# A change to a kernel

A Trainium2 kernel in raw Bass. Each change is traced through the code before it is run; then its result is given, and at the end why.

## The inputs

From the reference program:

~~~python
kernel_name = 'mk_gnn_ffn_d1_gnn_r8_44c12b'
~~~

The reference program's inputs, by name, type and shape:

~~~text
x: float32 [6250, 256]
src: int32 [106250]
dst: int32 [106250]
edge_type_400: int32 [106250]
L0_gnn_rel1: float32 [400, 256]
L0_gnn_W_in1: float32 [256, 256]
L0_gnn_W_out1: float32 [256, 256]
L0_gnn_W_loop1: float32 [256, 256]
L0_gnn_b1: float32 [256]
L0_gnn_rel2: float32 [400, 256]
L0_gnn_W_in2: float32 [256, 256]
L0_gnn_W_out2: float32 [256, 256]
L0_gnn_W_loop2: float32 [256, 256]
L0_gnn_b2: float32 [256]
L0_gnn_res: float32 [1]
L0_gnn_mu_w: float32 [256, 256]
L0_gnn_mu_b: float32 [256]
L0_ffn_Wr: float32 [256, 8]
L0_ffn_br: float32 [8]
L0_ffn_W1: float32 [8, 256, 512]
L0_ffn_b1: float32 [8, 512]
L0_ffn_W2: float32 [8, 512, 256]
L0_ffn_b2: float32 [8, 256]
L0_ffn_gamma: float32 [256]
L0_ffn_beta: float32 [256]
~~~

## The kernel

This version passes the check below. Parts that the changes do not touch are left out, as marked.

~~~python
from contextlib import ExitStack
import concourse.bass as bass
from concourse import mybir
ALU = mybir.AluOpType
ACT = mybir.ActivationFunctionType
F32 = mybir.dt.float32
I32 = mybir.dt.int32
U32 = mybir.dt.uint32
F32R = mybir.dt.float32r
AX_X = mybir.AxisListType.X
ds = bass.ds
P = 128
NODES, DIM = 6250, 256
DC = DIM // P
# ... lines 15 to 20 stand in the diff
RING = 16
GROUPS_IN_RING = RING // GROUP
TILES_HALF = -(-HALF // (P * RING)) * RING
TILES = 2 * TILES_HALF
GROUPS = TILES // GROUP
STEPS = TILES // RING
WIN = 80
# ... lines 28 to 30 left out
WINDOWS = -(-NODES // WIN)
ACC_W = NODES_PAD
assert NODES - 1 + WIN <= ACC_W
# ... lines 34 to 41 left out
HID = 512
HC = HID // P
EXPERTS = 8
TOP = 2
EPS = 1e-5
DEEP = 4
BUFS = 4
CAPACITY = float(-(-NODES * 5 // (4 * EXPERTS)))
def wait_past(eng, sem, value):
    if not isinstance(value, int) or value > 0:
        eng.wait_ge(sem, value)
def wait_apart(eng, sem, value, passed):
    if not isinstance(value, int) or value > 0:
        eng.wait_ge(sem, value)
        eng.sem_inc(passed, 1)
def over_chunks(eng, *stages, ring=2, deep=None):
    unroll = deep or ring
    def turn(c, step, q):
        for lag, stage in stages:
            if not isinstance(c, int) or 0 <= c - lag < CHUNKS:
# ... lines 62 to 69 left out
    with eng.Fori(apart, CHUNKS // unroll) as i:
        for q in range(unroll):
            turn(unroll * i + q, i, q)
    for c in range(CHUNKS // unroll * unroll, CHUNKS + last):
        turn(c, c // unroll, c % unroll)
class Scope:
# ... lines 76 to 82 left out
    def sb(self, name, shape, dt=F32):
        return self.ctx.enter_context(self.nc.sbuf_tensor(f"{self.name}_{name}", shape, dt))
    def ps(self, name, shape, dt=F32):
        return self.ctx.enter_context(self.nc.psum_tensor(f"{self.name}_{name}", shape, dt))
# ... lines 87 to 94 stand in the diff
    return pe.matmul(out, a[0], b[0], start=False, stop=last)
def phase_setup(nc, K, x, dst_tiles, src_tiles, res, emb, emb_t, types):
    with ExitStack() as ctx:
# ... lines 98 to 101 left out
        real = s.sb("real", [P, TILES])
# ... lines 103 to 112 left out
        e_t = s.sb("e_t", [P, BUFS, DC, CHUNK])
        stats = s.sb("stats", [P, BUFS, 2, 6])
        mv = s.sb("mv", [P, BUFS, 2, 2])
        rstd = s.sb("rstd", [P, BUFS, 2])
        tr = [s.ps(f"tr{b}", [P, DC, CHUNK]) for b in range(BUFS)]
# ... lines 118 to 127 left out
        mv_done = s.sem("mv_done")
        rstd_done = s.sem("rstd_done")
# ... lines 130 to 132 left out
        stored = [s.sem(f"stored{b}") for b in range(BUFS)]
# ... lines 134 to 136 left out
        def _(sp):
            sp.dma_start(dst_i[:], dst_tiles).then_inc(dst_in, 16)
            sp.dma_start(types_i[0:TYPE_ROWS], types.rearrange("(p k) -> p k", p=TYPE_ROWS)).then_inc(types_in, 16)
            sp.dma_start(K["res"][:], res.partition_broadcast(P)).then_inc(res_in, 16)
            sp.dma_start(K["src"][:], src_tiles).then_inc(src_in, 16)
            def load(c, b, n):
                wait_past(sp, emb_done, c + 1 - BUFS)
                sp.dma_start(x_rows[:, b], rows_of(x, c)).then_inc(x_in[b], 16)
            def store(c, b, n):
                sp.wait_ge(emb_done, c + 1)
                sp.dma_start(rows_of(emb, c), e_rows[:, b]).then_inc(stored[b], 16)
                sp.wait_ge(copied, c + 1)
                sp.dma_start(emb_t[ds(c, 1)].rearrange("o p f -> p (o f)"),
                             e_t[:, b].rearrange("p k n -> p (k n)")).then_inc(stored[b], 16)
# ... lines 151 to 153 left out
            for b in range(BUFS):
                sp.wait_ge(stored[b], 32 * -(-(CHUNKS - b) // BUFS))
        @block.gpsimd
        def _(pool):
# ... lines 158 to 161 left out
            pool.memset(K["minus_half"][:], -0.5).then_inc(consts, 1)
            pool.memset(K["eps"][:], EPS).then_inc(consts, 1)
# ... lines 164 to 175 left out
            def inverse_deviation(c, b, n):
                pool.wait_ge(mv_done, 2 * c + 2)
                wait_past(pool, emb_done, c + 1 - BUFS)
                pool.tensor_tensor(rstd[:, b], mv[:, b, :, 1], K["eps"][:], ALU.add).then_inc(rstd_done, 1)
                pool.wait_ge(rstd_done, 2 * c + 1)
                pool.tensor_tensor(rstd[:, b], rstd[:, b], K["minus_half"][:, 0:2], ALU.pow).then_inc(rstd_done, 1)
            over_chunks(pool, (0, inverse_deviation), ring=BUFS)
        @block.vector
        def _(dve):
# ... lines 185 to 204 left out
            def normalize(c, b, n):
# ... lines 206 to 208 left out
                for j in range(2):
                    ins = dve.tensor_scalar(e_rows[:, b, j], x_rows[:, b, j], mv[:, b, j, 0:1],
# ... lines 211 to 245 left out
            def copy(c, b, n):
                act.wait_ge(tr_done, c + 1)
                wait_past(act, stored[b], 32 * n)
                act.copy(e_t[:, b], tr[b][:]).then_inc(copied, 1)
# ... lines 250 to 272 left out
def phase_edges(nc, K, layer, nodes, rel):
    first = layer == 0
    with ExitStack() as ctx:
# ... lines 276 to 447 left out
        def _(pe):
# ... lines 449 to 492 left out
            def long():
                def sum_window(q):
                    for k in range(DC):
                        for part in (m_hi, m_lo):
                            for t in range(GROUP):
                                ins = pe.matmul(sums_t[0][:, k, :], part[:, q % 2, t, k * P:(k + 1) * P],
                                                sel_at(q, t, WIN), start=(part is m_hi and t == 0),
                                                stop=(part is m_lo and t == GROUP - 1))
                    if first:
                        for t in range(GROUP):
                            ins = pe.matmul(sums_t[0][:, DC, :], K["ones_r"][:], sel_at(q, t, WIN),
# ... lines 504 to 519 left out
def phase_dense(nc, K, layer, prev_t, next_t, next_rows, W_in, W_out, W_loop, b, tail=None):
    first = layer == 0
    with ExitStack() as ctx:
# ... lines 523 to 526 left out
        h_t = work[:, 0].rearrange("p b (k n) -> p b k n", k=DC)
        rows = work[:, 1].rearrange("p b (j d) -> p b j d", j=2)
        w = [s.sb(f"w{k}", [P, n_mat, DC, DIM], F32R) for k in range(2)]
        b_sb = s.sb("b", [P, DC])
        prev = s.sb("prev", [P, DEEP, DC, CHUNK])
        prev_parts = [s.sb(f"prev{k}", [P, 2, DC, CHUNK], F32R) for k in range(2)]
        scaled = [s.sb(f"scaled{k}", [P, 2, 2, DC, CHUNK], F32R) for k in range(2)]
        lin = [s.ps(f"lin{k}", [P, DC, CHUNK]) for k in range(2)]
        tr = [s.ps(f"tr{k}", [P, 2, DIM]) for k in range(2)]
        own = lin if first else [s.ps(f"own{k}", [P, DC, CHUNK]) for k in range(2)]
# ... lines 537 to 546 left out
        h_done = s.sem("h_done")
        tr_done = s.sem("tr_done")
        rows_done = s.sem("rows_done")
        rows_out = [s.sem(f"rows_out{k}") for k in range(2)]
# ... lines 551 to 555 left out
        else:
            x, mu_w, mu_b, x2_dram, xl_dram, Wr, br = tail
            route_in = s.sem("route_in")
            mub_sb = s.sb("mu_b", [P, DIM])
            xb = s.sb("xb", [P, DEEP, 2, DIM])
            x2 = xb
            h_parts = [s.sb(f"h{k}", [P, 2, DC, CHUNK], F32R) for k in range(2)]
            h_hi = s.sem("h_hi")
            h_lo = s.sem("h_lo")
            stats = s.sb("stats", [P, 2, 2, 6])
            mv = s.sb("mv", [P, 2, 2, 2])
            rstd = s.sb("rstd", [P, 2, 2])
            mu = [s.ps(f"mu{k}", [P, 2, DIM]) for k in range(2)]
            var = s.sb("var", [P, 2, 2])
            var_done = s.sem("var_done")
            minus_mean = s.sb("minus_mean", [P, 2, 2])
            x_in = [s.sem(f"x_in{k}") for k in range(DEEP)]
            normed = s.sem("normed")
            combined = s.sem("combined")
            centred = s.sem("centred")
            xb_done = s.sem("xb_done")
            mu_done = s.sem("mu_done")
            x2_done = s.sem("x2_done")
            stats_done = s.sem("stats_done")
            mv_done = s.sem("mv_done")
            rstd_done = s.sem("rstd_done")
            cols = K["zeros"][:].rearrange("p n k -> p (n k)").rearrange("p (k n) -> p k n", k=DC)
            cols_done = s.sem("cols_done")
            cols_hi = s.sem("cols_hi")
            cols_lo = s.sem("cols_lo")
            x2_out = [s.sem(f"x2_out{k}") for k in range(DEEP)]
        passed = s.sem("passed")
        act_passed = s.sem("act_passed")
# ... lines 589 to 591 left out
        def degrees(c):
            return K["deg"][:, ds(c * CHUNK, CHUNK)]
        def part(k, c):
            return K["ln_parts"][:, k, ds(c, 1)].rearrange("p o k n -> p (o k) n")
        def copies(c):
            return DC * (c + 1) + (DC if isinstance(c, int) and (c + 1) * CHUNK > NODES else 0)
        block = ctx.enter_context(nc.Block())
        def low_part(eng, h, c, b):
            eng.wait_ge(scaled_hi, 2 * c + h + 1)
            wait_past(eng, lin_done, c - 1)
            eng.tensor_tensor(scaled[1][:, b, h], sums(h, c).rearrange("p n k -> p k n"),
                              scaled[0][:, b, h].bitcast(F32), ALU.subtract).then_inc(scaled_lo[h], 1)
        @block.sync
        def _(sp):
            matrices = (W_in, W_out, W_loop) if first else (W_in, W_out, W_loop, mu_w)
# ... lines 607 to 611 left out
            if not first:
                sp.dma_start(mub_sb[:], mu_b.partition_broadcast(P)).then_inc(w_in, 16)
                sp.dma_start(K["wr"][:], Wr.rearrange("(c p) e -> p c e", p=P)).then_inc(route_in, 16)
                sp.dma_start(K["br"][:], br.partition_broadcast(P)).then_inc(route_in, 16)
            def load(c, b, n, d, m):
                wait_past(sp, h_done, c + 1 - DEEP)
                sp.dma_start(prev[:, d].rearrange("p k n -> p (k n)"),
                             prev_t[ds(c, 1)].rearrange("o p f -> p (o f)")).then_inc(prev_in[d], 16)
            def load_x(c, b, n, d, m):
                wait_apart(sp, rows_done, c + 1 - DEEP, sp_passed)
                wait_past(sp, x2_out[d], 16 * m)
                sp.dma_start(xb[:, d], rows_of(x, c)).then_inc(x_in[d], 16)
            def store_t(c, b, n, d, m):
                sp.wait_ge(h_done, c + 1)
                sp.dma_start(next_t[ds(c, 1)].rearrange("o p f -> p (o f)"),
                             h_t[:, b].rearrange("p k n -> p (k n)")).then_inc(t_out[b], 16)
            def store_rows(c, b, n, d, m):
                sp.wait_ge(rows_done, c + 1)
# ... lines 630 to 638 stand in the diff
                over_chunks(sp, (0, load), (2, load_x), (5, store_x2), deep=DEEP)
            if not first:
                sp.wait_ge(route_in, 32)
            for k in range(2):
                times = (CHUNKS + 1 - k) // 2
                sp.wait_ge(rows_out[k], 16 * times)
                if first:
                    sp.wait_ge(t_out[k], 16 * times)
            if not first:
                for d in range(DEEP):
                    sp.wait_ge(x2_out[d], 16 * -(-(CHUNKS - d) // DEEP))
        @block.gpsimd
        def _(pool):
            def previous_low(c, b, n, d, m):
                pool.wait_ge(prev_hi, c + 1)
                wait_past(pool, lin_done, c - 1)
                pool.tensor_tensor(prev_parts[1][:, b], prev[:, d], prev_parts[0][:, b].bitcast(F32),
                                   ALU.subtract).then_inc(prev_lo, 1)
            def scaled_low(c, b, n, d, m):
                low_part(pool, 1, c, b)
            if first:
                over_chunks(pool, (1, scaled_low), (1, previous_low), deep=DEEP)
                return
            pool.wait_ge(w_in, 16 * (n_mat + 2))
# ... lines 663 to 671 stand in the diff
                                   ALU.add).then_inc(xb_done, 1)
# ... lines 673 to 684 stand in the diff
        def _(dve):
            if first:
                dve.tensor_scalar(K["deg"][:], K["deg"][:], 1.0, None, ALU.max).then_inc(clamped, 1)
                dve.wait_ge(clamped, 1)
            def scale(c, b, n, d, m):
                if first:
                    dve.reciprocal(degrees(c), degrees(c)).then_inc(normed, 1)
                    dve.wait_ge(normed, c + 1)
                for h in range(2):
                    dve.tensor_tensor(sums(h, c), sums(h, c), degrees(c).unsqueeze(2).to_broadcast([P, CHUNK, DC]),
                                      ALU.mult).then_inc(scaled_done, 1)
            def scaled_low(c, b, n, d, m):
                low_part(dve, 0, c, b)
                if not first:
                    low_part(dve, 1, c, b)
# ... lines 700 to 727 stand in the diff
                    dve.tensor_tensor(w[1][:].rearrange("p a c m -> p (a c m)"), w_raw,
                                      w[0][:].rearrange("p a c m -> p (a c m)").bitcast(F32),
                                      ALU.subtract).then_inc(w_split, 1)
            if first:
# ... lines 732 to 736 left out
        def _(pe):
            pe.wait_ge(w_split, 2)
            def linear(c, b, n, d, m):
                pe.wait_ge(prev_lo, c + 1)
                for h in range(2):
                    pe.wait_ge(scaled_lo[h], c + 1)
                if first:
# ... lines 744 to 764 stand in the diff
                ins.then_inc(tr_done, 1)
# ... lines 766 to 772 stand in the diff
                ins.then_inc(mu_done, 1)
            def to_columns(c, b, n, d, m):
# ... lines 775 to 781 stand in the diff
            if first:
                over_chunks(pe, (0, linear), (1, to_rows), deep=DEEP)
# ... lines 784 to 786 left out
        def _(act):
            def first_high(c, *place):
                if isinstance(c, int) and c == 0:
                    if first:
                        scaled_high(c, *place)
                    act.wait_ge(w_in, 16 * (n_mat + (1 if first else 2)))
                    act.copy(w[0][:].rearrange("p a c m -> p (a c m)"), w_raw).then_inc(w_split, 1)
            def previous_high(c, b, n, d, m):
                act.wait_ge(prev_in[d], 16 * (m + 1))
                wait_past(act, lin_done, c - 1)
                act.copy(prev_parts[0][:, b], prev[:, d]).then_inc(prev_hi, 1)
            def scaled_high(c, b, n, d, m):
                if not first:
                    wait_past(act, lin_done, c - 1)
                for h in range(2):
                    if first:
                        wait_apart(act, scaled_done, 2 * c + h + 1, act_passed)
                    act.copy(scaled[0][:, b, h], sums(h, c).rearrange("p n k -> p k n")).then_inc(scaled_hi, 1)
            def later_high(c, *place):
                if not isinstance(c, int) or c > 0:
                    scaled_high(c, *place)
# ... lines 808 to 819 stand in the diff
            def clear(c, b, n, d, m):
                for h in range(2):
                    wait_apart(act, scaled_lo[h], c + 1, act_passed)
                    act.copy(K["acc"][:, ds(h * ACC_W + c * CHUNK, CHUNK), :], K["zeros"][:]).then_inc(cleared, 1)
            def tanh(c, b, n, d, m):
                if first:
                    act.wait_ge(lin_done, c + 1)
                    wait_past(act, tr_done, c - 1)
# ... lines 828 to 851 stand in the diff
            else:
                over_chunks(act, (2, tanh), (0, previous_high), (2, h_high), (0, scaled_high), (0, first_high),
                            (4, normalize), (6, copy_columns), deep=DEEP)
def phase_ffn(nc, K, x2_dram, xl_dram, W1, b1, W2, b2, gamma, beta, out):
    with ExitStack() as ctx:
        s = Scope(nc, ctx, "ffn")
        U = TOP * HC
        area = K["in_deg"][:]
        used = 0
        def carve(*shape, part):
# ... lines 862 to 865 left out
            at = part[:, used:used + size]
            used += size
            names = " ".join("abc"[:len(shape)])
            return at.rearrange(f"p ({names}) -> p {names}", **dict(zip("abc", shape[:-1])))
        w1 = [carve(TOP, DC, HID, part=area) for _ in range(2)]
        w2 = [carve(TOP, HC, DIM, part=area), s.sb("w2_lo", [P, TOP, HC, DIM], F32R)[:]]
        mean_b = s.sb("mean_b", [P, DC, P])[:]
        work = s.sb("work", [P, TOP * (HC * DIM + DC * HID)])[:]
        used = 0
        w2_raw = carve(TOP, HC, DIM, part=work)
        w1_raw = carve(TOP, DC, HID, part=work)
        used = 0
        y = carve(2, 2, DIM, part=work)
        o = carve(2, 2, DIM, part=work)
        full = carve(2, U // 2, CHUNK, part=work)
        hid = [s.sb(f"hid{k}", [P, 2, U, CHUNK], F32R) for k in range(2)]
        b2_sb = s.sb("b2", [P, TOP, DIM])
        affine = s.sb("affine", [P, 3, DIM])
        xl = s.sb("xl", [P, 2, 2, DIM])
        x2 = s.sb("x2", [P, 2, 2, DIM])
        b1_sb = s.sb("b1", [P, TOP, HC])
        mean = s.sb("mean", [P, DC])
        lg = s.sb("lg", [P, EXPERTS])
        ex = s.sb("ex", [P, EXPERTS])
        rw = s.sb("rw", [P, EXPERTS])
        cap = s.sb("cap", [P, EXPERTS])
        one = s.sb("one", [P, 8])
# ... lines 893 to 898 stand in the diff
        up = [s.ps(f"up{k}", [P, 512]) for k in range(4)]
        down = [s.ps(f"down{k}", [P, 2, DIM]) for k in range(2)]
        route = s.ps("route", [P, 512])
        small_in = s.sem("small_in")
        routed = s.sem("routed")
        mean_ready = s.sem("mean_ready")
# ... lines 905 to 910 stand in the diff
        w1_hi = s.sem("w1_hi")
        w1_lo = s.sem("w1_lo")
# ... lines 913 to 915 left out
        rows_in = [s.sem(f"rows_in{k}") for k in range(2)]
        biased = s.sem("biased")
        up_done = s.sem("up_done")
        gelu_done = s.sem("gelu_done")
        hid_hi = s.sem("hid_hi")
        hid_lo = s.sem("hid_lo")
        down_done = s.sem("down_done")
        y_done = s.sem("y_done")
        stats_done = s.sem("stats_done")
        mv_done = s.sem("mv_done")
        rstd_done = s.sem("rstd_done")
        z_done = s.sem("z_done")
        g_done = s.sem("g_done")
# ... lines 929 to 934 stand in the diff
            sp.dma_start(affine[:, 0], gamma.partition_broadcast(P)).then_inc(small_in, 16)
            sp.dma_start(affine[:, 1], beta.partition_broadcast(P)).then_inc(small_in, 16)
            sp.wait_ge(top_ready, 1)
            chosen = [sp.value_load(top_i[0:1, k:k + 1], min_val=0, max_val=EXPERTS - 1) for k in range(TOP)]
            for k, e in enumerate(chosen):
                sp.dma_start(w1_raw[:, k], W1[ds(e, 1)].rearrange("o (c p) f -> p (o c) f", p=P)).then_inc(w1_in[k], 16)
                sp.dma_start(b1_sb[:, k], b1[ds(e, 1)].rearrange("o (c p) -> p (o c)", p=P),
                             allow_slow_non_contiguous=True).then_inc(b1_in, 16)
            for k, e in enumerate(chosen):
                sp.dma_start(w2_raw[:, k], W2[ds(e, 1)].rearrange("o (c p) d -> p (o c) d", p=P)).then_inc(experts_in, 16)
# ... lines 945 to 955 stand in the diff
        @block.gpsimd
        def _(pool):
            pool.wait_ge(small_in, 32)
# ... lines 959 to 974 stand in the diff
            links = 0
            def link(ins):
                nonlocal links
                links += 1
# ... lines 979 to 988 stand in the diff
                dve.wait_ge(exp_done, turn)
                link(dve.tensor_reduce(one[:, 1:2], ex[:], AX_X, ALU.add))
                link(dve.reciprocal(one[:, 2:3], one[:, 1:2]))
                link(dve.tensor_scalar(rw[:], ex[:], one[:, 2:3], None, ALU.mult))
# ... lines 993 to 1000 stand in the diff
            dve.tensor_tensor(lg[:, 0:1], top[:, 1:2], top[:, 0:1], ALU.subtract).then_inc(shifted, 1)
            dve.wait_ge(exp_done, 3)
            link(dve.tensor_scalar(one[:, 3:4], ex[:, 0:1], 1.0, None, ALU.add))
# ... lines 1004 to 1011 stand in the diff
            dve.tensor_scalar(affine[:, 2], b2_sb[:, 0], w_top[:, 0:1], None, ALU.mult).then_inc(weighted, 1)
            dve.wait_ge(weighted, 3)
            dve.scalar_tensor_tensor(affine[:, 2], b2_sb[:, 1], w_top[:, 1:2], affine[:, 2], ALU.mult,
                                     ALU.add).then_inc(weighted, 1)
            def w2_low(c, *place):
                if isinstance(c, int) and c == 0:
                    dve.wait_ge(w2_split, 1)
                    dve.tensor_tensor(w2[1], w2_raw, w2[0].bitcast(F32), ALU.subtract).then_inc(w2_split, 1)
            def low(half):
# ... lines 1021 to 1050 stand in the diff
            pe.wait_ge(mean_ready, 1)
            for k in range(DC):
                ins = pe.matmul(route[:, 0:EXPERTS], mean_b[:, k], K["wr"][:, k], start=(k == 0), stop=(k == DC - 1))
# ... lines 1054 to 1066 stand in the diff
                pe.wait_ge(hid_lo, 2 * c + 2)
# ... lines 1068 to 1074 stand in the diff
                                      u == 0, u == U - 1)
                ins.then_inc(down_done, 1)
            over_chunks(pe, (0, widen), (1, narrow))
        @block.scalar
        def _(act):
            for turn in range(2):
                act.wait_ge(shifted, turn + 1)
# ... lines 1082 to 1090 stand in the diff
                    act.wait_ge(weighted, 2)
                    act.copy(w2[0], w2_raw).then_inc(w2_split, 1)
# ... lines 1093 to 1109 stand in the diff
    emb = nc.dram_tensor("emb", [NODES_PAD, DIM], F32, kind="Internal").ap()
    emb_t = nc.dram_tensor("emb_t", [CHUNKS, P, DC * CHUNK], F32, kind="Internal").ap()
    h = nc.dram_tensor("h", [NODES_PAD, DIM], F32, kind="Internal").ap()
    h_t = nc.dram_tensor("h_t", [CHUNKS, P, DC * CHUNK], F32, kind="Internal").ap()
    x2 = nc.dram_tensor("x2", [NODES_PAD, DIM], F32, kind="Internal").ap()
    xl = nc.dram_tensor("xl", [NODES_PAD, DIM], F32, kind="Internal").ap()
    with ExitStack() as ctx:
        K = {}
        def keep(name, shape, dt=F32):
            K[name] = ctx.enter_context(nc.sbuf_tensor(name, shape, dt))
        for name, shape, alias, alias_shape in (("acc", [P, 2 * ACC_W, DC], "ln_parts", [P, 2, CHUNKS, DC, CHUNK]),
                                                ("deg", [P, ACC_W], "in_deg", [P, ACC_W])):
            at = -(-nc.sbuf_base // 32) * 32
            keep(name, shape)
            K[alias] = nc.alloc_sbuf_tensor_at(alias, alias_shape, F32R, offset=at)
            assert nc.sbuf_base == at + 4 * shape[1] * (shape[2] if len(shape) == 3 else 1)
# ... lines 1126 to 1130 left out
        keep("minus_half", [P, 2])
        keep("eps", [P, 2])
        keep("zeros", [P, CHUNK, DC])
        keep("node_iota", [P, WIN])
        keep("res", [P, 1])
        keep("node_sums", [P, DC, CHUNKS])
        with ExitStack() as edge_tables:
# ... lines 1138 to 1144 left out
            phase_dense(nc, K, 0, emb_t, h_t, h, a["L0_gnn_W_in1"], a["L0_gnn_W_out1"], a["L0_gnn_W_loop1"],
# ... lines 1146 to 1178 left out
~~~

## The check

Each version is built for the chip and then run in the instruction-level simulator with its race detector on. The run must end, and the outputs must be finite and agree with the reference within bounds. A version can fail by a data race, a semaphore race, a deadlock, NaN or inf, wrong values, a read of memory that it has not written, or a refusal by the build. The simulator fills memory that was never written with NaN and refuses most reads of bytes that still belong to an earlier tile. The race detector takes semaphore waits and drains, with what follows from them, as order. Queue order serves between TensorE's matmuls and transposes, except in the row-tile case below; on another engine it does not order a compute instruction's write after an earlier compute instruction's read, whatever the distance. It also counts as data races, when nothing orders them, two engines on one PSUM bank and 32-partition quadrant, reads included; two matmuls from different row tiles of one tiling mode into one bank and quadrant; and two Pool instructions in which different Q7 cores both read or both write the same 16 partitions, the cores being counted from each operand's start partition. A wait on an engine's compute instruction covers its earlier compute instructions. Most reads of SBUF or PSUM bytes last written under another tensor's name are refused, padding included.

## Change 1, to the kernel above

~~~diff
--- before.py
+++ after.py
@@ -15,6 +15,7 @@
 CHUNK = 2 * P
 CHUNKS = -(-NODES // CHUNK)
 NODES_PAD = CHUNKS * CHUNK
+LAST_PARTS = -(-(NODES - (CHUNKS - 1) * CHUNK) // P)
 EDGES = 106250
 HALF = EDGES // 2
 GROUP = 4
@@ -87,8 +88,12 @@
     def sem(self, name):
         self.sems.append(self.nc.alloc_semaphore(f"{self.name}_{name}"))
         return self.sems[-1]
-def rows_of(dram, c):
-    return dram[ds(c * CHUNK, CHUNK), :].rearrange("(j p) d -> p j d", p=P)
+def parts(c):
+    return LAST_PARTS if isinstance(c, int) and c == CHUNKS - 1 else 2
+def width(c):
+    return P * parts(c)
+def rows_of(dram, c, n=2):
+    return dram[ds(c * CHUNK, n * P), :].rearrange("(j p) d -> p j d", p=P)
 def product(pe, out, a, b, first=True, last=True):
     pe.matmul(out, a[1], b[0], start=first, stop=False)
     pe.matmul(out, a[0], b[1], start=False, stop=False)
@@ -630,9 +635,9 @@
                 sp.dma_start(rows_of(next_rows, c), rows[:, b]).then_inc(rows_out[b], 16)
             def store_x2(c, b, n, d, m):
                 sp.wait_ge(x2_done, c + 1)
-                sp.dma_start(rows_of(x2_dram, c), x2[:, d]).then_inc(x2_out[d], 16)
+                sp.dma_start(rows_of(x2_dram, c, parts(c)), x2[:, d, 0:parts(c)]).then_inc(x2_out[d], 16)
                 sp.wait_ge(rows_done, c + 1)
-                sp.dma_start(rows_of(xl_dram, c), rows[:, b]).then_inc(rows_out[b], 16)
+                sp.dma_start(rows_of(xl_dram, c, parts(c)), rows[:, b, 0:parts(c)]).then_inc(rows_out[b], 16)
             if first:
                 over_chunks(sp, (0, load), (3, store_t), (4, store_rows), deep=DEEP)
             else:
@@ -663,9 +668,11 @@
             def inverse_deviation(c, b, n, d, m):
                 pool.wait_ge(var_done, 2 * c + 2)
                 wait_past(pool, rows_done, c - 1)
-                pool.tensor_tensor(rstd[:, b], var[:, b], K["minus_half"][:, 0:2], ALU.pow).then_inc(rstd_done, 1)
+                at = slice(0, parts(c))
+                pool.tensor_tensor(rstd[:, b, at], var[:, b, at], K["minus_half"][:, at], ALU.pow).then_inc(rstd_done, 1)
                 pool.wait_ge(rstd_done, c + 1)
-                pool.tensor_tensor(minus_mean[:, b], minus_mean[:, b], rstd[:, b], ALU.mult).then_inc(centred, 1)
+                pool.tensor_tensor(minus_mean[:, b, at], minus_mean[:, b, at], rstd[:, b, at], ALU.mult)\
+                    .then_inc(centred, 1)
             def add_bias(c, b, n, d, m):
                 pool.wait_ge(x_in[d], 16 * (m + 1))
                 pool.tensor_tensor(xb[:, d], xb[:, d], mub_sb[:].unsqueeze(1).to_broadcast([P, 2, DIM]),
@@ -673,12 +680,14 @@
             def columns_low(c, b, n, d, m):
                 pool.wait_ge(cols_done, copies(c))
                 pool.wait_ge(cols_hi, c + 1)
-                pool.tensor_tensor(part(1, c), cols, part(0, c).bitcast(F32),
+                at = slice(0, width(c))
+                pool.tensor_tensor(part(1, c)[:, :, at], cols[:, :, at], part(0, c)[:, :, at].bitcast(F32),
                                    ALU.subtract).then_inc(cols_lo, 1)
             def h_low(c, b, n, d, m):
                 pool.wait_ge(h_hi, c + 1)
                 wait_past(pool, mu_done, c - 1)
-                pool.tensor_tensor(h_parts[1][:, b], h_t[:, b], h_parts[0][:, b].bitcast(F32),
+                at = slice(0, width(c))
+                pool.tensor_tensor(h_parts[1][:, b, :, at], h_t[:, b, :, at], h_parts[0][:, b, :, at].bitcast(F32),
                                    ALU.subtract).then_inc(h_lo, 1)
             over_chunks(pool, (4, inverse_deviation), (0, previous_low), (2, h_low), (2, add_bias), (6, columns_low), deep=DEEP)
         @block.vector
@@ -700,28 +709,32 @@
             def combine(c, b, n, d, m):
                 dve.wait_ge(lin_done, c + 1)
                 wait_past(dve, h_lo, c - 1)
-                dve.tensor_tensor(h_t[:, b], lin[b][:], degrees(c).unsqueeze(1).to_broadcast([P, DC, CHUNK]),
+                at = slice(0, width(c))
+                dve.tensor_tensor(h_t[:, b, :, at], lin[b][:, :, at],
+                                  degrees(c)[:, at].unsqueeze(1).to_broadcast([P, DC, width(c)]),
                                   ALU.mult).then_inc(normed, 1)
                 dve.wait_ge(normed, c + 1)
-                dve.tensor_tensor(h_t[:, b], h_t[:, b], own[b][:], ALU.add).then_inc(combined, 1)
+                dve.tensor_tensor(h_t[:, b, :, at], h_t[:, b, :, at], own[b][:, :, at], ALU.add).then_inc(combined, 1)
             def residual(c, b, n, d, m):
                 dve.wait_ge(tanh_done, DC * c + DC)
-                dve.scalar_tensor_tensor(h_t[:, b], h_t[:, b], K["res"][:, 0:1], prev[:, d], ALU.mult,
-                                         ALU.add).then_inc(h_done, 1)
+                at = slice(0, width(c))
+                dve.scalar_tensor_tensor(h_t[:, b, :, at], h_t[:, b, :, at], K["res"][:, 0:1], prev[:, d, :, at],
+                                         ALU.mult, ALU.add).then_inc(h_done, 1)
             def moments(c, b, n, d, m):
                 dve.wait_ge(mu_done, c + 1)
                 dve.wait_ge(xb_done, c + 1)
-                dve.tensor_tensor(x2[:, d], xb[:, d], mu[b][:], ALU.add).then_inc(x2_done, 1)
+                at = slice(0, parts(c))
+                dve.tensor_tensor(x2[:, d, at], xb[:, d, at], mu[b][:, at], ALU.add).then_inc(x2_done, 1)
                 dve.wait_ge(x2_done, c + 1)
-                for j in range(2):
+                for j in range(parts(c)):
                     dve.bn_stats(stats[:, b, j], x2[:, d, j]).then_inc(stats_done, 1)
                 wait_past(dve, rows_done, c - 1)
-                for j in range(2):
+                for j in range(parts(c)):
                     wait_apart(dve, stats_done, 2 * c + 1 + j, passed)
                     dve.bn_aggr(mv[:, b, j], stats[:, b, j]).then_inc(mv_done, 1)
-                dve.wait_ge(mv_done, 2 * c + 2)
-                dve.tensor_scalar(var[:, b], mv[:, b, :, 1], EPS, None, ALU.add).then_inc(var_done, 1)
-                dve.tensor_scalar(minus_mean[:, b], mv[:, b, :, 0], -1.0, None, ALU.mult).then_inc(var_done, 1)
+                dve.wait_ge(mv_done, 2 * c + parts(c))
+                dve.tensor_scalar(var[:, b, at], mv[:, b, at, 1], EPS, None, ALU.add).then_inc(var_done, 1)
+                dve.tensor_scalar(minus_mean[:, b, at], mv[:, b, at, 0], -1.0, None, ALU.mult).then_inc(var_done, 1)
             def weights_low(c, *place):
                 if isinstance(c, int) and c == 0:
                     dve.wait_ge(w_split, 1)
@@ -744,21 +757,22 @@
                     wait_past(pe, tanh_done, 2 * c - 2)
                 else:
                     wait_past(pe, combined, c - 1)
+                at = slice(0, width(c))
                 for o in range(DC):
                     cols = slice(o * P, (o + 1) * P)
                     for k in range(DC):
-                        product(pe, own[b][:, o, :], [v[:, 2, k, cols] for v in w],
-                                [v[:, b, k] for v in prev_parts], k == 0, not first and k == DC - 1)
+                        product(pe, own[b][:, o, at], [v[:, 2, k, cols] for v in w],
+                                [v[:, b, k, at] for v in prev_parts], k == 0, not first and k == DC - 1)
                     for h in range(2):
                         for k in range(DC):
-                            ins = product(pe, lin[b][:, o, :], [v[:, h, k, cols] for v in w],
-                                          [v[:, b, h, k] for v in scaled], not first and h == 0 and k == 0,
+                            ins = product(pe, lin[b][:, o, at], [v[:, h, k, cols] for v in w],
+                                          [v[:, b, h, k, at] for v in scaled], not first and h == 0 and k == 0,
                                           h == 1 and k == DC - 1)
                 ins.then_inc(lin_done, 1)
             def to_rows(c, b, n, d, m):
                 pe.wait_ge(h_done, c + 1)
                 wait_past(pe, rows_done, c - 1)
-                for j in range(2):
+                for j in range(parts(c)):
                     for k in range(DC):
                         ins = pe.transpose(tr[b][:, j, k * P:(k + 1) * P], h_t[:, b, k, j * P:(j + 1) * P],
                                            K["ident"][:])
@@ -766,7 +780,7 @@
             def project(c, b, n, d, m):
                 pe.wait_ge(h_lo, c + 1)
                 wait_past(pe, x2_done, c - 1)
-                for j in range(2):
+                for j in range(parts(c)):
                     for k in range(DC):
                         ins = product(pe, mu[b][:, j, :], [v[:, b, k, j * P:(j + 1) * P] for v in h_parts],
                                       [v[:, 3, k, :] for v in w], k == 0, k == DC - 1)
@@ -775,7 +789,7 @@
                 pe.wait_ge(rows_done, c + 1)
                 wait_past(pe, cols_hi, c - 1)
                 for k in range(DC):
-                    for j in range(2):
+                    for j in range(parts(c)):
                         ins = pe.transpose(tr[b][:, k, j * P:(j + 1) * P], rows[:, b, j, k * P:(k + 1) * P],
                                            K["ident"][:])
                 ins.then_inc(tr_done, 1)
@@ -808,12 +822,13 @@
             def h_high(c, b, n, d, m):
                 act.wait_ge(h_done, c + 1)
                 wait_past(act, mu_done, c - 1)
-                act.copy(h_parts[0][:, b], h_t[:, b]).then_inc(h_hi, 1)
+                at = slice(0, width(c))
+                act.copy(h_parts[0][:, b, :, at], h_t[:, b, :, at]).then_inc(h_hi, 1)
             def normalize(c, b, n, d, m):
                 act.wait_ge(centred, c + 1)
                 wait_past(act, tr_done, c - 1)
                 wait_past(act, rows_out[b], 16 * n)
-                for j in range(2):
+                for j in range(parts(c)):
                     ins = act.activation(rows[:, b, j], x2[:, d, j], ACT.Identity, bias=minus_mean[:, b, j:j + 1],
                                          scale=rstd[:, b, j:j + 1])
                 ins.then_inc(rows_done, 1)
@@ -828,24 +843,26 @@
                     wait_past(act, t_out[b], 16 * n)
                 else:
                     act.wait_ge(combined, c + 1)
+                at = slice(0, width(c))
                 for o in range(DC):
-                    act.activation(h_t[:, b, o], lin[b][:, o, :] if first else h_t[:, b, o], ACT.Tanh,
+                    act.activation(h_t[:, b, o, at], lin[b][:, o, at] if first else h_t[:, b, o, at], ACT.Tanh,
                                    bias=b_sb[:, o:o + 1]).then_inc(tanh_done, 1)
             def copy_rows(c, b, n, d, m):
                 act.wait_ge(tr_done, c + 1)
                 wait_past(act, rows_out[b], 16 * n)
-                act.copy(rows[:, b], tr[b][:]).then_inc(rows_done, 1)
+                act.copy(rows[:, b, 0:parts(c)], tr[b][:, 0:parts(c)]).then_inc(rows_done, 1)
             def copy_columns(c, b, n, d, m):
                 act.wait_ge(tr_done, c + 1)
                 wait_past(act, cols_lo, c)
                 whole = not isinstance(c, int) or (c + 1) * CHUNK <= NODES
                 real = CHUNK if whole else NODES - c * CHUNK
+                at = slice(0, width(c))
                 for k in range(DC):
                     act.activation(cols[:, k, 0:real], tr[b][:, k, 0:real], ACT.Copy,
                                    accum_out=K["node_sums"][:, k, ds(c, 1)]).then_inc(cols_done, 1)
                     if not whole:
-                        act.copy(cols[:, k, real:], tr[b][:, k, real:]).then_inc(cols_done, 1)
-                act.copy(part(0, c), tr[b][:]).then_inc(cols_hi, 1)
+                        act.copy(cols[:, k, real:width(c)], tr[b][:, k, real:width(c)]).then_inc(cols_done, 1)
+                act.copy(part(0, c)[:, :, at], tr[b][:, :, at]).then_inc(cols_hi, 1)
             if first:
                 over_chunks(act, (3, tanh), (1, first_high), (1, later_high), (1, previous_high), (4, copy_rows),
                             (2, clear), deep=DEEP)
@@ -893,6 +910,7 @@
         top = s.sb("top", [P, 8])
         top_i = s.sb("top_i", [P, 8], U32)
         w_top = s.sb("w_top", [P, TOP])
+        first_gelu = s.sb("first_gelu", [P, 1])
         stats = s.sb("stats", [P, 2, 2, 6])
         mv = s.sb("mv", [P, 2, 2, 2])
         rstd = s.sb("rstd", [P, 2, 2])
@@ -905,6 +923,7 @@
         logits_done = s.sem("logits_done")
         shifted = s.sem("shifted")
         exp_done = s.sem("exp_done")
+        warm = s.sem("warm")
         top_ready = s.sem("top_ready")
         w1_in = [s.sem(f"w1_in{k}") for k in range(TOP)]
         b1_in = s.sem("b1_in")
@@ -929,6 +948,7 @@
         o_done = s.sem("o_done")
         stored = [s.sem(f"stored{k}") for k in range(2)]
         passed = s.sem("passed")
+        act_passed = s.sem("act_passed")
         block = ctx.enter_context(nc.Block())
         @block.sync
         def _(sp):
@@ -945,11 +965,12 @@
                 sp.dma_start(b2_sb[:, k], b2[ds(e, 1)].rearrange("o d -> (o d)").partition_broadcast(P)).then_inc(experts_in, 16)
             def load(c, b, n):
                 wait_past(sp, o_done, c - 1)
-                sp.dma_start(xl[:, b], rows_of(xl_dram, c)).then_inc(rows_in[b], 16)
-                sp.dma_start(x2[:, b], rows_of(x2_dram, c)).then_inc(rows_in[b], 16)
+                at = slice(0, parts(c))
+                sp.dma_start(xl[:, b, at], rows_of(xl_dram, c, parts(c))).then_inc(rows_in[b], 16)
+                sp.dma_start(x2[:, b, at], rows_of(x2_dram, c, parts(c))).then_inc(rows_in[b], 16)
             def store(c, b, n):
                 sp.wait_ge(o_done, c + 1)
-                sp.dma_start(rows_of(out, c), o[:, b]).then_inc(stored[b], 16)
+                sp.dma_start(rows_of(out, c, parts(c)), o[:, b, 0:parts(c)]).then_inc(stored[b], 16)
             over_chunks(sp, (0, load), (2, store))
             for k in range(2):
                 sp.wait_ge(stored[k], 16 * ((CHUNKS + 1 - k) // 2))
@@ -959,16 +980,17 @@
             pool.wait_ge(weighted, 4)
             def add_bias(c, b, n):
                 pool.wait_ge(rows_in[b], 32 * (n + 1))
-                pool.tensor_tensor(xl[:, b], xl[:, b], affine[:, 2].unsqueeze(1).to_broadcast([P, 2, DIM]),
-                                   ALU.add).then_inc(biased, 1)
-                pool.tensor_tensor(x2[:, b], x2[:, b], affine[:, 1].unsqueeze(1).to_broadcast([P, 2, DIM]),
-                                   ALU.add).then_inc(biased, 1)
+                at = slice(0, parts(c))
+                for v, k in ((xl, 2), (x2, 1)):
+                    pool.tensor_tensor(v[:, b, at], v[:, b, at], affine[:, k].unsqueeze(1).to_broadcast([P, parts(c), DIM]),
+                                       ALU.add).then_inc(biased, 1)
             def inverse_deviation(c, b, n):
-                pool.wait_ge(mv_done, 2 * c + 2)
+                at = slice(0, parts(c))
+                pool.wait_ge(mv_done, 2 * c + parts(c))
                 wait_past(pool, z_done, 2 * c - 2)
-                pool.tensor_tensor(rstd[:, b], mv[:, b, :, 1], K["eps"][:], ALU.add).then_inc(rstd_done, 1)
+                pool.tensor_tensor(rstd[:, b, at], mv[:, b, at, 1], K["eps"][:, at], ALU.add).then_inc(rstd_done, 1)
                 pool.wait_ge(rstd_done, 2 * c + 1)
-                pool.tensor_tensor(rstd[:, b], rstd[:, b], K["minus_half"][:, 0:2], ALU.pow).then_inc(rstd_done, 1)
+                pool.tensor_tensor(rstd[:, b, at], rstd[:, b, at], K["minus_half"][:, at], ALU.pow).then_inc(rstd_done, 1)
             over_chunks(pool, (0, add_bias), (0, inverse_deviation))
         @block.vector
         def _(dve):
@@ -979,10 +1001,9 @@
                 ins.then_inc(routed, 1)
                 dve.wait_ge(routed, links)
             link(dve.tensor_reduce(mean[:], K["node_sums"][:], AX_X, ALU.add))
-            link(dve.tensor_scalar(mean[:], mean[:], 1.0 / NODES, None, ALU.mult))
             dve.tensor_copy(mean_b, mean[:].unsqueeze(2).to_broadcast([P, DC, P])).then_inc(mean_ready, 1)
             dve.wait_ge(logits_done, 1)
-            link(dve.tensor_tensor(lg[:], route[:, 0:EXPERTS], K["br"][:], ALU.add))
+            link(dve.scalar_tensor_tensor(lg[:], route[:, 0:EXPERTS], 1.0 / NODES, K["br"][:], ALU.mult, ALU.add))
             def softmax(turn):
                 link(dve.tensor_reduce(one[:, 0:1], lg[:], AX_X, ALU.max))
                 dve.tensor_scalar(lg[:], lg[:], one[:, 0:1], None, ALU.subtract).then_inc(shifted, 1)
@@ -993,8 +1014,7 @@
             softmax(1)
             link(dve.tensor_scalar(cap[:], rw[:], float(NODES), CAPACITY, ALU.mult, ALU.max))
             link(dve.reciprocal(cap[:], cap[:]))
-            link(dve.tensor_scalar(cap[:], cap[:], CAPACITY, None, ALU.mult))
-            link(dve.tensor_tensor(lg[:], rw[:], cap[:], ALU.mult))
+            link(dve.scalar_tensor_tensor(lg[:], cap[:], CAPACITY, rw[:], ALU.mult, ALU.mult))
             softmax(2)
             link(dve.max(top[:], rw[:]))
             dve.max_index(top_i[:], top[:], rw[:]).then_inc(top_ready, 1)
@@ -1004,8 +1024,11 @@
             link(dve.reciprocal(w_top[:, 0:1], one[:, 3:4]))
             link(dve.tensor_tensor(w_top[:, 1:2], ex[:, 0:1], w_top[:, 0:1], ALU.mult))
             for k in range(TOP):
-                dve.wait_ge(w1_hi, k + 1)
-                dve.tensor_tensor(w1[1][:, k], w1_raw[:, k], w1[0][:, k].bitcast(F32), ALU.subtract).then_inc(w1_lo, 1)
+                for half in range(2):
+                    dve.wait_ge(w1_hi, 2 * k + half + 1)
+                    at = slice(half * HID // 2, (half + 1) * HID // 2)
+                    dve.tensor_tensor(w1[1][:, k, :, at], w1_raw[:, k, :, at], w1[0][:, k, :, at].bitcast(F32),
+                                      ALU.subtract).then_inc(w1_lo, 1)
             dve.wait_ge(experts_in, 64)
             for k in range(TOP):
                 dve.tensor_scalar(w2_raw[:, k], w2_raw[:, k], w_top[:, k:k + 1], None, ALU.mult).then_inc(weighted, 1)
@@ -1021,30 +1044,33 @@
                 def stage(c, b, n):
                     dve.wait_ge(hid_hi, 2 * c + half + 1)
                     at = slice(half * U // 2, (half + 1) * U // 2)
-                    dve.tensor_tensor(hid[1][:, b, at], full[:, half], hid[0][:, b, at].bitcast(F32),
+                    to = slice(0, width(c))
+                    dve.tensor_tensor(hid[1][:, b, at, to], full[:, half, :, to], hid[0][:, b, at, to].bitcast(F32),
                                       ALU.subtract).then_inc(hid_lo, 1)
                 return stage
             def moments(c, b, n):
                 dve.wait_ge(down_done, c + 1)
                 dve.wait_ge(biased, 2 * c + 2)
-                dve.tensor_tensor(y[:, b], down[b][:], xl[:, b], ALU.add).then_inc(y_done, 1)
+                at = slice(0, parts(c))
+                dve.tensor_tensor(y[:, b, at], down[b][:, at], xl[:, b, at], ALU.add).then_inc(y_done, 1)
                 dve.wait_ge(y_done, c + 1)
-                for j in range(2):
+                for j in range(parts(c)):
                     dve.bn_stats(stats[:, b, j], y[:, b, j]).then_inc(stats_done, 1)
-                for j in range(2):
+                for j in range(parts(c)):
                     wait_apart(dve, stats_done, 2 * c + 1 + j, passed)
                     dve.bn_aggr(mv[:, b, j], stats[:, b, j]).then_inc(mv_done, 1)
             def finish(c, b, n):
                 dve.wait_ge(rstd_done, 2 * c + 2)
-                for j in range(2):
+                at = slice(0, parts(c))
+                for j in range(parts(c)):
                     dve.tensor_scalar(y[:, b, j], y[:, b, j], mv[:, b, j, 0:1], rstd[:, b, j:j + 1],
                                       ALU.subtract, ALU.mult).then_inc(z_done, 1)
-                dve.wait_ge(z_done, 2 * c + 2)
-                dve.tensor_tensor(y[:, b], y[:, b], affine[:, 0].unsqueeze(1).to_broadcast([P, 2, DIM]),
+                dve.wait_ge(z_done, 2 * c + parts(c))
+                dve.tensor_tensor(y[:, b, at], y[:, b, at], affine[:, 0].unsqueeze(1).to_broadcast([P, parts(c), DIM]),
                                   ALU.mult).then_inc(g_done, 1)
                 dve.wait_ge(g_done, c + 1)
                 wait_past(dve, stored[b], 16 * n)
-                dve.tensor_tensor(o[:, b], y[:, b], x2[:, b], ALU.add).then_inc(o_done, 1)
+                dve.tensor_tensor(o[:, b, at], y[:, b, at], x2[:, b, at], ALU.add).then_inc(o_done, 1)
             over_chunks(dve, (2, moments), (0, low(0)), (2, finish), (0, low(1)), (0, w2_low))
         @block.tensor
         def _(pe):
@@ -1054,13 +1080,14 @@
             ins.then_inc(logits_done, 1)
             def widen(c, b, n):
                 for u in range(U):
-                    if isinstance(c, int) and c == 0 and u % HC == 0:
-                        pe.wait_ge(w1_lo, u // HC + 1)
+                    if isinstance(c, int) and c == 0 and u % (HC // 2) == 0:
+                        pe.wait_ge(w1_lo, u // (HC // 2) + 1)
                     wait_past(pe, gelu_done, U * c + u - 3)
                     for k in range(DC):
-                        ins = product(pe, up[u % 4][:, 0:CHUNK],
+                        ins = product(pe, up[u % 4][:, 0:width(c)],
                                       [w[:, u // HC, k, (u % HC) * P:(u % HC + 1) * P] for w in w1],
-                                      [K["ln_parts"][:, part, ds(c, 1), k].rearrange("p o n -> p (o n)") for part in range(2)],
+                                      [K["ln_parts"][:, part, ds(c, 1), k, 0:width(c)].rearrange("p o n -> p (o n)")
+                                       for part in range(2)],
                                       k == 0, k == DC - 1)
                     ins.then_inc(up_done, 1)
             def narrow(c, b, n):
@@ -1068,7 +1095,7 @@
                 wait_past(pe, y_done, c - 1)
                 if isinstance(c, int) and c == 0:
                     pe.wait_ge(w2_split, 2)
-                for j in range(2):
+                for j in range(parts(c)):
                     for u in range(U):
                         ins = product(pe, down[b][:, j, :], [h[:, b, u, j * P:(j + 1) * P] for h in hid],
                                       [w[:, u // HC, u % HC] for w in w2],
@@ -1082,9 +1109,12 @@
                 act.activation(ex[:], lg[:], ACT.Exp).then_inc(exp_done, 1)
             act.wait_ge(shifted, 3)
             act.activation(ex[:, 0:1], lg[:, 0:1], ACT.Exp).then_inc(exp_done, 1)
+            act.activation(first_gelu[:], K["eps"][:, 0:1], ACT.Gelu).then_inc(warm, 1)
             for k in range(TOP):
                 act.wait_ge(w1_in[k], 16)
-                act.copy(w1[0][:, k], w1_raw[:, k]).then_inc(w1_hi, 1)
+                for half in range(2):
+                    at = slice(half * HID // 2, (half + 1) * HID // 2)
+                    act.copy(w1[0][:, k, :, at], w1_raw[:, k, :, at]).then_inc(w1_hi, 1)
             act.wait_ge(b1_in, 16 * TOP)
             def w2_high(c, *place):
                 if isinstance(c, int) and c == 0:
@@ -1093,17 +1123,20 @@
             def gelu(half):
                 def stage(c, b, n):
                     wait_past(act, hid_lo, 2 * c + half - 1)
+                    if isinstance(c, int) and c == 0:
+                        wait_apart(act, w1_lo, 2 * half + 2, act_passed)
                     for v in range(U // 2):
                         u = half * U // 2 + v
                         act.wait_ge(up_done, U * c + u + 1)
-                        act.activation(full[:, half, v], up[u % 4][:, 0:CHUNK], ACT.Gelu,
+                        act.activation(full[:, half, v, 0:width(c)], up[u % 4][:, 0:width(c)], ACT.Gelu,
                                        bias=b1_sb[:, u // HC, u % HC:u % HC + 1]).then_inc(gelu_done, 1)
                 return stage
             def high(half):
                 def stage(c, b, n):
                     act.wait_ge(gelu_done, U * c + (half + 1) * U // 2)
                     wait_past(act, down_done, c - 1)
-                    act.copy(hid[0][:, b, half * U // 2:(half + 1) * U // 2], full[:, half]).then_inc(hid_hi, 1)
+                    to = slice(0, width(c))
+                    act.copy(hid[0][:, b, half * U // 2:(half + 1) * U // 2, to], full[:, half, :, to]).then_inc(hid_hi, 1)
                 return stage
             over_chunks(act, (0, gelu(0)), (0, high(0)), (0, gelu(1)), (0, high(1)), (0, w2_high))
 def build(nc, a, out):
~~~

### Trace

1. The diff in order.
   - Helpers: `LAST_PARTS`, `parts`, `width`, and an `n` argument for `rows_of`.
   - Dense: `store_x2`, Pool deviation and low parts, DVE combine/residual/moments, PE linear/transposes/project, and ACT copies are trimmed at the last chunk.
   - FFN allocations: `first_gelu` (4 B per partition), semaphores `warm` and `act_passed`.
   - FFN: trimmed loads, stores, bias, deviation, moments, finish, widen, narrow, gelu and high. 1/NODES moves to the logits, and the cap multiplies are fused.
   - The w1 split goes into four halves (`w1_hi`, `w1_lo` to 4). An early Gelu is added, and a `w1_lo` wait comes before gelu at chunk 0.

2. Helper values: 6250/256 gives `CHUNKS` 25 and `NODES_PAD` 6400. The last chunk holds 106 nodes, so `LAST_PARTS` is 1 and `width(24)` is 128. Does chunk 24 always come as a Python int? `CHUNKS // unroll * unroll` is 24 for unroll 4 and for unroll 2, so loop turns stop at 23 and chunk 24 is reached only in the unrolled tail at any lag. Loop turns keep 2 and 256.

3. Layer 0, chunk 24, b = 0. tanh and residual write `h_t[:, 0, :, 0:128]`, but `store_t` still sends all of `h_t[:, b]`. Is the rest unwritten? Chunk 22 wrote those columns in full under the same name, so they are old but finite, and `h_done` 25 covers them. `store_rows` sends `rows[:, 0, 1]`, also left by chunk 22. DRAM rows 6272 to 6399 thus hold copies of other rows, but they are padding beyond node 6249.

4. Layer 1 counts at chunk 24. `prev` and the scaled parts are still made over all 256 columns. `linear` writes 0:128 of `own` and `lin`; combine, residual, `h_high` and `h_low` read exactly that width. Each product group still opens with `start` on its own o, after the previous o in that bank is finished, so clearing the bank's bits, as the Trainium skill's PSUM page describes, drops no partial sum.

5. Moments: 24 chunks give `stats_done` 48, and chunk 24 adds one, met by the wait for 2*24+1 = 49. `mv_done` ends at 49, and the wait is `2 * c + parts(c)` = 49. `var_done` keeps two increments per chunk, so Pool's wait for 50 is met. Pool's operands are all [P, 1], and normalize uses j = 0 only. `rows_done`, `x2_out` and `rows_out` keep one completion per chunk, so the final waits hold.

6. Columns: `to_columns` fills `tr[:, k, 0:128]`. With `real` = 106, the accumulating copy takes 0:106 and the other 106:128, two increments per k, agreeing with `copies(24)` = 2*25+2 = 52. Both parts are written at 0:128. `ln_parts` aliases `acc`, so would FFN read 128:256 under another name? `widen` slices `0:width(c)`, so it does not. The o dimension merged there has size 1.

7. FFN routing: dropping the mean's scale leaves `mean_b` as sums. The logits are (sum·Wr)·(1/6250) + br, equal up to rounding. That instruction has one PSUM tensor input, within DVE's limit. `link` counts its own increments, so removing two links shifts no constant. `(cap*CAPACITY)*rw` equals the former pair, and `lg`'s earlier ACT reader is covered by `exp_done`.

8. The w1 split: ACT copies k0h0, k0h1, k1h0, k1h1; DVE waits `w1_hi` 1, 2, 3, 4 and raises `w1_lo` likewise. PE waits 1 at u = 0, 2 at u = 2, 3 at u = 4, 4 at u = 6. u = 0,1 use columns 0:256 and u = 2,3 use 256:512, so each wait covers its weights, the high half included through DVE's wait.

9. Does `full` overwrite `w1_raw` too early? In `work`, `w2_raw` takes floats 0 to 2047 and `w1_raw` 2048 to 4095; `y` and `o` take 2048 floats, then `full` begins at 2048. So `full[:, 0]` lies on `w1_raw[:, 0]` and `full[:, 1]` on `w1_raw[:, 1]`. gelu u = 0 could follow `w1_lo` 1, while v = 1 lands on columns 256:512 of c = 0, still unread by DVE. The new `wait_apart(act, w1_lo, 2 * half + 2, act_passed)` asks 2 for half 0 and 4 for half 1: every DVE reader, and ACT's own copy through `w1_hi`, is past. It closes.

10. Could that wait deadlock? ACT has issued all four copies before it. DVE reaches its four subtractions after the exponentials and needs nothing from gelu. PE fills four `up` buffers without a gelu. The chain advances. `act_passed` has only ACT as incrementer.

11. The early Gelu reads `K["eps"]`, written by Pool in setup under that name, and writes a private tile nobody reads; `warm` has no waiter. Growth is 4 bytes before padding.

12. FFN tail: `hid` and `full` are cut to 128, narrow uses j = 0, `down[:, 0:1]` feeds `y`. `stats_done` needs 49; `mv_done` 49 on Pool; `rstd_done` rises by two, 50; `z_done` 49. The loads read only rows that `store_x2` wrote, below 6272. `o[:, b, 0:1]` is written before the store. `biased` still rises by two per chunk.

13. Output: `rows_of(out, 24, 1)` writes rows 6144 to 6271, where 256 rows went before. Rows 6272 to 6399 of a padded output stay unwritten. Does the check read them? The shape of `out` and its trimming stand in left-out lines. The 6250 real rows are all written, and the printed lines show no reader of the rest.

14. Weighing: no count, order or shape fails on the printed lines. The riskiest new access is the gelu write into `full` over `w1_raw` with the finer `w1_lo`, closed by the added ACT wait. The unwritten padded output rows remain a smaller doubt. The forecast is a pass.

Verdict before the run: it passes the check (chance of passing: 85 in 100).

### Result

The version passed the check. It also gave the right result on a Trainium2 chip.

## Why change 1 passed

A near version failed with a data race:

~~~text
RaceCondition: Single-core race (core 0)
WRITE(ffn_work) without proper synchronization with prior op READ(ffn_work) which is DVE instruction #3022, but this WRITE is only synchronized with DVE instructions through #3021.
Prior Instruction I-45119 : DVE TensorTensor wait:S[ffn_w1_hi]>=2 out=[dt.float32r@in_deg_50_set+2304:[[6400, 128], [512, 2], [1, 256]]] in=[dt.float32@ffn_work_set+2304:[[4096, 128], [512, 2], [1, 256]], dt.float32@in_deg_50_set+256:[[6400, 128], [512, 2], [1, 256]]] op=AluOpType.subtract  update:S[ffn_w1_lo]++1
[cut]
~~~

From that version to this one:

~~~diff
--- before.py
+++ after.py
@@ -949,4 +949,5 @@
         stored = [s.sem(f"stored{k}") for k in range(2)]
         passed = s.sem("passed")
+        act_passed = s.sem("act_passed")
         block = ctx.enter_context(nc.Block())
         @block.sync
@@ -1123,4 +1124,6 @@
                 def stage(c, b, n):
                     wait_past(act, hid_lo, 2 * c + half - 1)
+                    if isinstance(c, int) and c == 0:
+                        wait_apart(act, w1_lo, 2 * half + 2, act_passed)
                     for v in range(U // 2):
                         u = half * U // 2 + v
~~~

The riskiest place is `full`, carved over the raw w1 weights in `work`. `w1_raw` covers floats 2048 to 4095. After `y` and `o`, `full` starts at 2048 too, so `full[:, 0, 1]` is floats 2304 to 2559: columns 256:512 of `w1_raw[:, 0]` at c = 0.

The old code had one DVE subtraction per k, and PE waited `u // HC + 1`, so a gelu's `up_done` implied that the whole k had been read. With the halves, u = 0 and u = 1 need only `w1_lo` 1, which says nothing about k = 0, half 1.

The near version lacks the wait. The instruction in its message waits `ffn_w1_hi` >= 2 and reads `ffn_work` at +2304, so it is that second subtraction; the write was ordered only through the DVE instruction before it. The writer's line is cut; it is likely the Gelu for u = 1.

Here `wait_apart(act, w1_lo, 2 * half + 2, act_passed)` makes ACT wait for 2 before half 0 and 4 before half 1. Each waited subtraction has finished reading, and ACT's own copy precedes it through `w1_hi`. Half 1 (u = 5 over k = 1, half 1) would likely race likewise; not run.

The deciding rule is the check's: an overwrite needs a wait that covers the earlier read on another engine. The code supplies it.

The trace in hindsight. The forecast was right. Step 9 decided it: it places `full` on `w1_raw`, sees that v = 1 lands on columns DVE has not read, and closes this with the added ACT wait. The near version's message confirms that overlap. Step 10 rightly finds no cycle: u = 0 to 3 need no gelu. The counts 49, 50 and 52 recompute. Step 13's doubt about the padded output rows rested on left-out lines; the pass settles it for this check, and the chip run also gave the right result.

To carry over. When one semaphore step is split into finer ones, recheck every buffer reuse that relied on the coarse step through a chain of engines. Here PE could start after half of a weight was split, and without the added wait the gelu could then overwrite raw columns that DVE had still to read.
